# Transformer layer with cross-attention, causal rotary self-attention and four-bit gated feed-forward

A Trainium2 kernel in raw Bass, and a series of changes to it. Each change is traced through the code, then its result is given.

The kernel runs four phases in turn: cross-attention, per-head self-attention, a merge of the heads with the output projection and residual, and a gated feed-forward network. Each phase gives each engine that it uses its own program, and semaphores with counted thresholds order loads, matmuls, PSUM moves and stores. After cross-attention, tokens are handled in `NT` = 4 tiles of 512; self-attention steps through 8 head pairs per tile and stores its fp16 high and low parts of z to `z_scratch` in DRAM. In the merge the sync program reloads z and the residual rows, the tensor engine multiplies z by `wo_hi` and `wo_lo`, GpSimd adds `early.b_o` to the residual in `x2`, and the vector engine adds the projection and decodes weights in between. `x2` lies over `hqk_hi` and `early.second_z` over `hqk_lo`, so `load_for_merge` starts its loads only after the last key projection has filled its bank.

## The inputs

The reference program's inputs, by name, type and shape:

~~~text
x: float32 [32, 64, 512]
ctx_2048: float32 [32, 256, 512]
mask_BxSx4224_bf0: bool [32, 64, 1056]
L0_xattn_wq: float32 [512, 512]
L0_xattn_wk: float32 [512, 512]
L0_xattn_wv: float32 [512, 512]
L0_xattn_wo: float32 [512, 512]
L0_attn_W_Q: float32 [16, 512, 128]
L0_attn_b_Q: float32 [16, 128]
L0_attn_W_K: float32 [16, 512, 128]
L0_attn_b_K: float32 [16, 128]
L0_attn_W_V: float32 [16, 512, 128]
L0_attn_b_V: float32 [16, 128]
L0_attn_W_O: float32 [16, 128, 512]
L0_attn_b_O: float32 [512]
L0_ffn_gate_up_packed: int32 [2816, 64]
L0_ffn_gate_up_scales: float16 [4, 2816]
L0_ffn_down_packed: int32 [512, 176]
L0_ffn_down_scales: float16 [11, 512]
~~~

## The kernel

This version passes the check below. Parts that the changes do not touch are left out, as marked.

~~~python
from contextlib import ExitStack
import concourse.bass as bass
from concourse import mybir
F32 = mybir.dt.float32
F16 = mybir.dt.float16
I32 = mybir.dt.int32
ALU = mybir.AluOpType
ACT = mybir.ActivationFunctionType
P = 128
B, S, D = 32, 64, 512
KV = 256
TOK = B * S
TILE = 512
NT = TOK // TILE
TT = TILE // P
KD = D // P
HEADS, DH = 16, 128
HALF = DH // 2
PAIRS = HEADS // 2
FF = 1408
FB = FF // P
LN_EPS = 1e-5
RMS_EPS = 1e-6
LOWEST = -3.0e38
XS = 2.0 ** 8
WS = 2.0 ** 11
AS = 2.0 ** 6
XATTN_SCALE = float(D) ** -0.5
HEAD_SCALE = float(DH) ** -0.5
RSQRT_MAGIC = 0x5F3759DF
class Banks:
    def __init__(self, nc, ctx, name, before, body):
        self.filled = [ctx.enter_context(nc.semaphore(f"{name}_bank{b}_filled")) for b in range(8)]
        self.moved = [ctx.enter_context(nc.semaphore(f"{name}_bank{b}_moved")) for b in range(8)]
        self.ahead, self.uses, self.at = [0] * 8, [0] * 8, {}
        for unit, bank in before:
            self.at["before", unit] = (bank, self.ahead[bank])
            self.ahead[bank] += 1
        for unit, bank in body:
            self.at["body", unit] = (bank, self.uses[bank])
            self.uses[bank] += 1
# ... lines 42 to 46 left out
    def bank(self, t, unit):
        return self.place(t, unit)[0]
# ... lines 49 to 52 left out
    def wait_filled(self, eng, t, unit):
        bank, earlier = self.place(t, unit)
        eng.wait_ge(self.filled[bank], earlier + 1)
    def wait_moved(self, eng, t, unit):
        bank, earlier = self.place(t, unit)
        eng.wait_ge(self.moved[bank], earlier + 1)
# ... lines 59 to 69 left out
    def fills(self, ins, t, unit):
        ins.then_inc(self.filled[self.bank(t, unit)], 1)
    def moves(self, ins, t, unit):
        ins.then_inc(self.moved[self.bank(t, unit)], 1)
ROOT_STEPS = 2 + 9
RMS_STEPS = 1 + ROOT_STEPS
# ... lines 76 to 128 left out
HALF_TILE = 2 * P
NH = TOK // HALF_TILE
def xattn_phase(nc, psum, ident, x_rows, ctx_kv, ctx_t, wq, wk, wv, wo, identity, x1_rows, w_hi, w_lo, w_rows, xn, stat,
                head_weights, hqk_hi, hqk_lo):
    with ExitStack() as ctx:
        def sb(name, shape, dt):
            return ctx.enter_context(nc.sbuf_tensor("xa_" + name, shape, dt))
        def sem(name):
            return ctx.enter_context(nc.semaphore("xa_" + name))
# ... lines 138 to 176 left out
        def psum_of(t, unit, n=512):
            return psum[:, banks.bank(t, unit), 0:n]
        def rows_of(tensor, first, n):
            return tensor[first:first + n, :].rearrange("(b p) d -> p b d", p=P)
        def block_of(i):
            return slice(i * P, (i + 1) * P)
        block = ctx.enter_context(nc.Block())
        @block.sync
        def _(sp):
            def load_x(j):
                sp.dma_start(xn[:, 2 * (j % 2):2 * (j % 2) + 2, :], rows_of(x_rows, j * HALF_TILE, HALF_TILE)).then_inc(x_loaded[j % 2], 16)
            def load_weight(i, w):
                sp.dma_start(w_rows[:, i % 2, :].rearrange("p (b d) -> p b d", d=D), rows_of(w, 0, D)).then_inc(rows_loaded[i % 2], 16)
            def load_kv_t(j, p):
                sp.dma_start(kv_t[:, p, :, :, :], ctx_t[2 * j + p, :, :, :, :]).then_inc(kv_t_loaded[p], 16)
            def load_kv(j, p):
                sp.dma_start(kv[:, p, :, :], ctx_kv[2 * j + p, :, :, :]).then_inc(kv_loaded[p], 16)
            def load_residual(j):
                sp.dma_start(x1[:, j % 2, :, :], rows_of(x_rows, j * HALF_TILE, HALF_TILE)).then_inc(res_loaded[j % 2], 16)
            def load_head_rows(i):
                sp.dma_start(w_rows[:, i % 2, :], head_weights[block_of(i), :]).then_inc(rows_loaded[i % 2], 16)
# ... lines 198 to 215 left out
            for j in range(NH):
# ... lines 217 to 231 left out
                if j == NH - 2:
                    for n in range(2):
                        sp.wait_ge(x1_stored[n], 32)
                    for i in range(2):
                        banks.wait_filled(sp, *turned(NH - 1, i))
                    sp.dma_start(xn[:, :, :], rows_of(x1_rows, 0, TILE)).then_inc(first_x1_loaded, 16)
                if not last_tile:
                    for p in range(2):
# ... lines 240 to 245 left out
                for p in range(2):
                    banks.wait_moved(sp, j, ("out", p))
                    sp.dma_start(x1_rows[(2 * j + p) * P:(2 * j + p + 1) * P, :], x1[:, j % 2, p, :]).then_inc(x1_stored[j % 2], 16)
            sp.wait_ge(head_lo_done, NH)
            load_head_rows(NH + 1)
# ... lines 251 to 532 left out
class Sections:
    def __init__(self, nc, ctx, name, sections):
        self.filled = [ctx.enter_context(nc.semaphore(f"{name}_bank{b}_filled")) for b in range(8)]
        self.moved = [ctx.enter_context(nc.semaphore(f"{name}_bank{b}_moved")) for b in range(8)]
        self.uses = {s: [0] * 8 for s in sections}
        self.where = {}
        for s, units in sections.items():
            for unit, bank in units:
                self.where[unit] = (bank, self.uses[s][bank])
                self.uses[s][bank] += 1
    def bank(self, unit):
        return self.where[unit][0]
# ... lines 545 to 554 left out
    def wait_filled(self, eng, runs, unit):
        eng.wait_ge(self.filled[self.bank(unit)], self.earlier(runs, unit) + 1)
    def wait_moved(self, eng, runs, unit):
        eng.wait_ge(self.moved[self.bank(unit)], self.earlier(runs, unit) + 1)
    def fills(self, ins, unit):
        ins.then_inc(self.filled[self.bank(unit)], 1)
    def moves(self, ins, unit):
        ins.then_inc(self.moved[self.bank(unit)], 1)
HEADS_SMALL = 6
WO_STEP = 4
MERGE_BANKS = (4, 0)
class Early:
    def __init__(self, hqk_hi, hqk_lo):
        flat = hqk_lo[:, :, :].rearrange("p a n -> p (a n)")
        at = [0]
        def take(n):
            at[0] += n
            return flat[:, at[0] - n:at[0]]
        half = HEADS // 2
        self.x2 = hqk_hi[:, :, :].rearrange("p a n -> p (a n)").bitcast(F32).rearrange("p (b d) -> p b d", d=D)
        self.second_z = tuple(take(half * TILE).rearrange("p (h t) -> p h t", t=TILE) for _ in range(2))
        self.b_o = take(2 * D).bitcast(F32)
        self.codes = take(2 * GU).bitcast(I32)
        self.gu_scale_f16 = take(KD * 2 * FB)
        self.shift = take(2).bitcast(I32)
class EarlySems:
    def __init__(self, nc, ctx):
        self.z_loaded = ctx.enter_context(nc.semaphore("early_z_loaded"))
        self.x1_loaded = ctx.enter_context(nc.semaphore("early_x1_loaded"))
        self.b_loaded = ctx.enter_context(nc.semaphore("early_b_loaded"))
        self.small_loaded = ctx.enter_context(nc.semaphore("early_small_loaded"))
        self.codes_loaded = ctx.enter_context(nc.semaphore("early_codes_loaded"))
def codes_of(gu_codes, g):
    words = gu_codes[WORDS * g:WORDS * (g + 1), :]
    return words.unsqueeze(0).broadcast_to([8, WORDS, GU])
def merge_heads(pe, out, z, wo_hi, wo_lo, half, at):
    z_hi, z_lo = z
    n = HEADS // 2
    for i in range(n):
        head = half * n + i
        pe.matmul(out, z_hi[:, i, at], wo_hi[:, head, :], start=(head == 0), stop=False)
        pe.matmul(out, z_hi[:, i, at], wo_lo[:, head, :], start=False, stop=False)
        last = pe.matmul(out, z_lo[:, i, at], wo_hi[:, head, :], start=False, stop=(head == HEADS - 1))
    return last
def z_of(z_scratch, hi_or_lo, half, t):
    n = HEADS // 2
    return z_scratch[hi_or_lo, half * n:(half + 1) * n, :, bass.ds(t * TILE, TILE)].rearrange("h d t -> d h t")
def heads_phase(nc, psum, ident, x1_rows, xn, stat, head_weights, hqk_hi, hqk_lo, w_rows, b_q, b_k, b_v,
                rope_cos, rope_sin, causal, w_o, wo_hi, wo_lo, z_scratch, first_z, small_loaded_z_stored,
                early, early_sems, b_o, shifts, gu_scales, gu_codes):
    with ExitStack() as ctx:
        def sb(name, shape, dt):
            return ctx.enter_context(nc.sbuf_tensor("hd_" + name, shape, dt))
        def sem(name):
            return ctx.enter_context(nc.semaphore("hd_" + name))
        WIDE = HEADS * DH
        SEQS = TILE // S
        wv_hi, wv_lo = sb("wv_hi", [P, KD, WIDE], F16), sb("wv_lo", [P, KD, WIDE], F16)
        xt_hi, xt_lo = sb("xt_hi", [P, KD, TILE], F16), sb("xt_lo", [P, KD, TILE], F16)
        bias = sb("bias", [P, 2, 2, PAIRS], F32)
        bias_v = sb("bias_v", [P, HEADS], F32)
        cos, sin = sb("cos", [P, S], F32), sb("sin", [P, S], F32)
        mask = sb("mask", [P, S], F32)
        products = sb("products", [P, 2, 4, TILE], F32)
        rotated = sb("rotated", [P, 2, 2, TILE], F32)
        v = sb("v", [P, TT, 2 * DH], F32)
        probs = sb("probs", [P, SEQS, S], F32)
        probs_t = sb("probs_t", [P, 2, TT, P], F32)
        top, low_top = sb("top", [P, SEQS], F32), sb("low_top", [P, SEQS], F32)
        total, inv_total = sb("total", [P, SEQS], F32), sb("inv_total", [P, SEQS], F32)
        z_hi, z_lo = sb("z_hi", [P, 2, TILE], F16), sb("z_lo", [P, 2, TILE], F16)
        loaded = [sem("rows0_loaded"), sem("rows1_loaded")]
        w_hi_done, w_lo_done = sem("w_hi_done"), sem("w_lo_done")
# ... lines 628 to 637 left out
            "att": [("scores", 4), ("probs", 5), (("z", 0), 0), (("z", 1), 1)],
            "last": [("last_scores", 2), ("last_probs", 3), (("last_z", 0), 0), (("last_z", 1), 1)] +
                    [(("merge", i), MERGE_BANKS[0] + i) for i in range(TT)],
        })
        def psum_of(unit):
            return psum[:, banks.bank(unit), :]
        def rows_of(first):
            return x1_rows[first:first + TILE, :].rearrange("(b p) d -> p b d", p=P)
        class Step:
            def __init__(self, t, pair, turn_next=False, att=True, proj=True, last_tile=False):
                a, turns = t * PAIRS + pair, t + 1
                self.a, self.t, self.pair, self.next_pair = a, t, pair, (pair + 1) % PAIRS
                self.first_token = t * TILE
                self.turn_next, self.att, self.proj = turn_next, att, proj
                self.last_tile = last_tile
                self.turns = turns
                self.runs_scores = {"att": a}
                self.runs_turn = {"turn": turns, "proj": a + 1, "att": a}
                self.turns_now = turns + 1 if turn_next else turns
                g = a + 1
                self.runs_proj = {"turn": self.turns_now, "proj": g, "att": a if att else 0}
                self.runs_z = {"turn": self.turns_now, "proj": g + 1 if proj else g, "att": a}
                self.scores, self.probs, self.z = "scores", "probs", "z"
                if not proj:
                    self.runs_scores = self.runs_z
                    self.scores, self.probs, self.z = "last_scores", "last_probs", "last_z"
        def for_each_step(step):
            step(Step(0, -1, att=False))
            def tile(t, last_tile):
                for pair in range(PAIRS):
                    ends = pair == PAIRS - 1
                    step(Step(t, pair, turn_next=ends and not last_tile, proj=not (ends and last_tile), last_tile=last_tile))
            for t in range(NT):
                tile(t, t == NT - 1)
        block = ctx.enter_context(nc.Block())
        @block.sync
        def _(sp):
            for dst, src in ((cos, rope_cos), (sin, rope_sin), (mask, causal)):
                sp.dma_start(dst[:, :], src).then_inc(small_loaded_z_stored, 16)
            for w, b in enumerate((b_q, b_k)):
                sp.dma_start(bias[:, w, :, :], b).then_inc(small_loaded_z_stored, 16)
            sp.dma_start(bias_v[:, :], b_v).then_inc(small_loaded_z_stored, 16)
            for k in range(2, KD):
                sp.wait_ge(w_lo_done, k - 1)
                sp.dma_start(w_rows[:, k % 2, :], head_weights[(2 * KD + k) * P:(2 * KD + k + 1) * P, :]).then_inc(loaded[k % 2], 16)
            def load_first_z():
                sp.wait_ge(w_lo_done, KD + NT)
                sp.wait_ge(small_loaded_z_stored, 16 * (HEADS_SMALL + 2 * ((NT - 1) * PAIRS + WO_STEP + 1)))
                for half in range(2):
                    sp.dma_start(first_z[half], z_of(z_scratch, half, 0, 0)).then_inc(first_z_loaded, 16)
            def load_for_merge(last_proj):
                banks.wait_filled(sp, last_proj, ("k", 1))
                for half in range(2):
                    sp.dma_start(early.second_z[half], z_of(z_scratch, half, 1, 0)).then_inc(early_sems.z_loaded, 16)
                sp.dma_start(early.x2[:, 0:TT, :], rows_of(0)).then_inc(early_sems.x1_loaded, 16)
                sp.dma_start(early.b_o, b_o.broadcast_to([P, D])).then_inc(early_sems.b_loaded, 16)
                sp.dma_start(early.shift, shifts).then_inc(early_sems.small_loaded, 16)
                sp.dma_start(early.gu_scale_f16, gu_scales).then_inc(early_sems.small_loaded, 16)
                sp.dma_start(early.codes, codes_of(gu_codes, 0)).then_inc(early_sems.codes_loaded, 16)
            def load_wo(t):
                sp.wait_ge(w_lo_done, t + KD)
                sp.dma_start(w_rows[:, 0, :], w_o[:, t * (4 * D):(t + 1) * (4 * D)]).then_inc(loaded[0], 16)
            def step(s):
                if not s.att:
                    load_wo(0)
                    return
                if not s.proj:
                    load_for_merge({"turn": NT, "proj": s.a})
                if s.pair == 0 and not s.last_tile:
                    sp.wait_ge(xt_hi_done, s.t * KD + KD)
                    sp.dma_start(xn[:, :, :], rows_of(s.t * TILE + TILE)).then_inc(x_loaded, 16)
                for h in range(2):
                    banks.wait_moved(sp, s.runs_z, (s.z, h))
                for half, z in enumerate((z_hi, z_lo)):
                    sp.dma_start(z_scratch[half, s.pair * 2:s.pair * 2 + 2, :, s.first_token:s.first_token + TILE].rearrange("h d t -> d h t"),
                                 z[:, :, :]).then_inc(small_loaded_z_stored, 16)
                if s.pair == WO_STEP:
                    if s.last_tile:
                        load_first_z()
                    else:
                        load_wo(s.t + 1)
            for_each_step(step)
        @block.gpsimd
        def _(pool):
            def step(s):
                if not s.proj:
                    return
                for w in range(2):
                    banks.wait_moved(pool, s.runs_proj, ("qk"[w], 1))
                    pool.tensor_tensor(rotated[0:HALF, w, 0, :], products[0:HALF, w, 0, :], products[0:HALF, w, 2, :], ALU.subtract)
                    pool.tensor_tensor(rotated[HALF:P, w, 1, :], products[HALF:P, w, 1, :], products[HALF:P, w, 3, :],
                                       ALU.add).then_inc(pool_rotated, 1)
            for_each_step(step)
        @block.tensor
        def _(pe):
# ... lines 733 to 744 left out
            def project(s, w, half, turned=False):
                unit = ("qk"[w], half)
                banks.wait_room(pe, s.runs_proj, unit)
                pair = s.next_pair
                cols = slice(pair * DH + half * (WIDE // 2), pair * DH + half * (WIDE // 2) + DH)
                left = [(hqk_hi[:, w * KD + k, cols], hqk_lo[:, w * KD + k, cols]) for k in range(KD)]
                for k in range(KD):
# ... lines 752 to 820 left out
        def _(act):
            def first_halves(runs):
                for k in range(KD):
                    banks.wait_filled(act, runs, ("x", k))
                    act.activation(xt_hi[:, k, :], psum_of(("x", k)), ACT.Copy).then_inc(xt_hi_done, 1)
            first_halves({})
            for k in range(KD):
                if k >= 2:
                    act.wait_ge(loaded[k % 2], 16)
                act.activation(wv_hi[:, k, :], w_rows[:, k % 2, :], ACT.Copy, scale=WS).then_inc(w_hi_done, 1)
            def step(s):
                if s.turn_next:
                    first_halves(s.runs_turn)
                if s.att:
                    act.wait_ge(low_top_ready, s.a + 1)
                    for n in range(SEQS):
                        last = act.activation(probs[:, n, :], probs[:, n, :], ACT.Exp, bias=low_top[:, n:n + 1],
                                              scale=HEAD_SCALE, accum_out=total[:, n:n + 1])
                    last.then_inc(exp_done, 1)
                    banks.wait_filled(act, s.runs_scores, s.probs)
                    for n in range(2):
                        keys = slice(n * S, (n + 1) * S)
                        turned = psum_of(s.probs)[keys, :].rearrange("p (i h q) -> p h i q", h=2, q=S)
                        last = act.activation(probs_t[keys, :, :, keys], turned, ACT.Copy)
                    banks.moves(last, s.probs)
                    for h in range(2):
                        banks.wait_filled(act, s.runs_z, (s.z, h))
                        if h == 0:
                            act.wait_ge(small_loaded_z_stored, s.a * 32 + 16 * HEADS_SMALL)
                        act.activation(z_hi[:, h, :], psum_of((s.z, h)), ACT.Identity,
                                       bias=bias_v[:, s.pair * 2 + h:s.pair * 2 + h + 1]).then_inc(z_hi_done, 1)
                if s.proj:
                    for half in range(2):
                        unit = ("v", half)
                        banks.wait_filled(act, s.runs_proj, unit)
                        banks.moves(act.activation(v[:, 2 * half:2 * half + 2, :].rearrange("p i d -> p (i d)"), psum_of(unit), ACT.Copy,
                                                   scale=AS / (XS * WS)), unit)
                if s.pair == WO_STEP - 1:
                    act.wait_ge(loaded[0], s.t * 16 + 32)
                    act.activation(wo_hi[:, s.t * 4:s.t * 4 + 4, :].rearrange("p n m -> p (n m)"), w_rows[:, 0, :], ACT.Copy,
                                   scale=WS).then_inc(wo_hi_done, 1)
            act.wait_ge(bias_scaled, 2)
            act.wait_ge(zeros_set, 1)
            for_each_step(step)
        @block.vector
        def _(dve):
# ... lines 867 to 871 left out
            for k in range(KD):
                dve.wait_ge(w_hi_done, k + 1)
                dve.scalar_tensor_tensor(wv_lo[:, k, :], w_rows[:, k % 2, :], WS, wv_hi[:, k, :],
                                         ALU.mult, ALU.subtract).then_inc(w_lo_done, 1)
            dve.wait_ge(small_loaded_z_stored, 16 * HEADS_SMALL)
            dve.tensor_scalar(bias[:, :, :, :].rearrange("p a b q -> p (a b q)"), bias[:, :, :, :].rearrange("p a b q -> p (a b q)"),
                              XS * WS, None, ALU.mult).then_inc(bias_scaled, 1)
            dve.tensor_scalar(bias_v[:, :], bias_v[:, :], AS, None, ALU.mult).then_inc(bias_scaled, 1)
            dve.wait_ge(bias_scaled, 2)
            dve.memset(probs_t[:, :, :, :], 0.0).then_inc(zeros_set, 1)
            def by_sequence(ap):
                return ap.rearrange("p (s n) -> p s n", n=S)
            def table(t):
# ... lines 885 to 908 left out
            def step(s):
                if s.turn_next:
                    second_halves(s.runs_turn, s.turns)
                if s.att:
# ... lines 913 to 922 left out
                    dve.wait_ge(inv_done, s.a + 1)
                    dve.tensor_tensor(probs[:, :, :], probs[:, :, :], inv_total[:, :].unsqueeze(2).broadcast_to([P, SEQS, S]),
                                      ALU.mult).then_inc(probs_ready, 1)
                if s.proj:
                    rotate(s, 0)
                    rotate(s, 1)
                if s.att:
                    for h in range(2):
                        dve.wait_ge(z_hi_done, s.a * 2 + (h + 1))
                        banks.moves(dve.scalar_tensor_tensor(z_lo[:, h, :], psum_of((s.z, h)), bias_v[:, s.pair * 2 + h:s.pair * 2 + h + 1],
                                                             z_hi[:, h, :], ALU.add, ALU.subtract), (s.z, h))
            for_each_step(step)
ZW_UNSCALE = 1.0 / (AS * WS)
FS = 2.0 ** 6
HS = 1.0 / FS
FP4_AS_F16 = 2.0 ** 14
GU = 2 * FF
WORDS_DOWN = FF // 8
WORDS = 16
WHOLE = P
REST = (WORDS_DOWN - WHOLE) // 16
# ... lines 944 to 950 left out
def merge_phase(nc, psum, z_scratch, x1_rows, wo_hi, wo_lo, gu_codes, down_codes, down_scales,
                first_z, z_stored, early, early_sems, xn, stat, gu, gu_scale, down_hi, down_lo):
    with ExitStack() as ctx:
        def sb(name, shape, dt):
            return ctx.enter_context(nc.sbuf_tensor("mg_" + name, shape, dt))
        def sem(name):
            return ctx.enter_context(nc.semaphore("mg_" + name))
        z_pairs, x2 = (first_z, early.second_z), early.x2
        codes = early.codes, down_hi[:, :, :].rearrange("p b d -> p (b d)").bitcast(I32)
        shift, gu_scale_f16 = early.shift, early.gu_scale_f16
        down_c = sb("down_c", [P, 1 + REST, D], I32)
        down_scale = sb("down_scale", [P, 1 + REST, D], F16)
        PIECE, HALF_DOWN = 352, D // 2
        sign, magnitude = sb("sign", [P, PIECE], I32), sb("magnitude", [P, PIECE], I32)
        value = sb("value", [P, 2, PIECE], F32)
        gu_loaded = [sem("gu0_loaded"), sem("gu1_loaded")]
        down_loaded, step, gu_decoded = sem("down_loaded"), sem("step"), sem("gu_decoded")
        hi_done, lo_done, value_ready = sem("hi_done"), sem("lo_done"), sem("value_ready")
        x1_loaded, x1_ready = sem("x1_loaded"), sem("x1_ready")
        z_loaded = [sem("z0_loaded"), sem("z1_loaded")]
        z_used = [sem("z0_used"), sem("z1_used")]
        merged, added, ln_step, xn_ready = sem("merged"), sem("added"), sem("ln_step"), sem("xn_ready")
        def bank_of(t, i):
            return MERGE_BANKS[t % 2] + i
        block = ctx.enter_context(nc.Block())
        gu_jobs = [(g, slice(c, c + PIECE)) for g in range(KD) for c in range(0, GU, PIECE)]
        jobs = []
        for j in range(8 + REST):
            row, bit = (0, 4 * j) if j < 8 else (j - 7, 0)
            for c in range(0, D, HALF_DOWN):
                at = slice(c, c + HALF_DOWN)
                jobs.append((down_c[:, row, at], bit, down_scale[:, row, at], down_hi[:, j, at], down_lo[:, j, at]))
        SMALL, DOWN_LOADS = 2, 1 + 8 + 2 * REST
        @block.sync
        def _(sp):
            def load_z(t, half):
                for hi_or_lo, z in enumerate(z_pairs[half]):
                    sp.dma_start(z, z_of(z_scratch, hi_or_lo, half, t)).then_inc(z_loaded[half], 16)
            def load_x1(t):
                sp.dma_start(x2[:, t * TT:(t + 1) * TT, :],
                             x1_rows[t * TILE:(t + 1) * TILE, :].rearrange("(b p) d -> p b d", p=P)).then_inc(x1_loaded, 16)
            load_z(1, 0)
            sp.dma_start(codes[1], codes_of(gu_codes, 1)).then_inc(gu_loaded[1], 16)
            load_x1(1)
            sp.wait_ge(z_used[1], 1)
            load_z(1, 1)
            for t in range(2, NT):
                load_x1(t)
            sp.dma_start(down_c[:, 0, :], down_codes[0:WHOLE, :]).then_inc(down_loaded, 16)
            for g in range(8):
                sp.dma_start(down_scale[16 * g:16 * g + 16, 0, :], down_scales[g:g + 1, :].broadcast_to([16, D])).then_inc(down_loaded, 16)
            for q in range(REST):
                words = down_codes[WHOLE + 16 * q:WHOLE + 16 * q + 16, :]
                sp.dma_start(down_c[:, 1 + q, :], words.unsqueeze(0).broadcast_to([8, 16, D])).then_inc(down_loaded, 16)
                sp.dma_start(down_scale[:, 1 + q, :], down_scales[8 + q:9 + q, :].broadcast_to([P, D])).then_inc(down_loaded, 16)
            for t in range(2, NT):
                if t == NT - 1:
                    sp.wait_ge(z_stored, 16 * (HEADS_SMALL + 2 * NT * PAIRS))
                for half in range(2):
                    sp.wait_ge(z_used[half], t - 1 + half)
                    load_z(t, half)
        @block.gpsimd
        def _(pool):
            pool.wait_ge(early_sems.b_loaded, 16)
            pool.wait_ge(early_sems.x1_loaded, 16)
            for b in range(NT * TT):
                if b == TT:
                    pool.wait_ge(x1_loaded, 16 * (NT - 1))
                pool.tensor_tensor(x2[:, b, :], x2[:, b, :], early.b_o, ALU.add).then_inc(x1_ready, 1)
            for n, (_, _, _, hi, lo) in enumerate(jobs):
                pool.wait_ge(hi_done, n + 1)
                pool.tensor_tensor(lo, value[:, n % 2, 0:hi.shape[-1]], hi, ALU.subtract).then_inc(lo_done, 1)
        @block.tensor
        def _(pe):
            for t in range(NT):
                for half in range(2):
                    if t == 0 and half == 0:
                        continue
                    if t == 0:
                        pe.wait_ge(early_sems.z_loaded, 32)
                    else:
                        pe.wait_ge(z_loaded[half], 32 * t)
                    for i in range(TT):
                        if half == 0 and t >= 2:
                            pe.wait_ge(added, (t - 2) * TT + (i + 1))
                        last = merge_heads(pe, psum[:, bank_of(t, i), :], z_pairs[half], wo_hi, wo_lo, half, slice(i * P, (i + 1) * P))
                        if half == 1 and i < TT - 1:
                            last.then_inc(merged, 1)
                    last.then_inc(z_used[half], 1)
        @block.scalar
        def _(act):
            for g in range(2, KD):
                act.wait_ge(gu_decoded, g - 1)
                act.dma_start(codes[g % 2], codes_of(gu_codes, g)).then_inc(gu_loaded[g % 2], 16)
            for n, (_, _, _, hi, _) in enumerate(jobs):
                act.wait_ge(value_ready, n + 1)
                act.activation(hi, value[:, n % 2, 0:hi.shape[-1]], ACT.Copy).then_inc(hi_done, 1)
        @block.vector
        def _(dve):
# ... lines 1050 to 1054 left out
            def decode_gu(job):
                g, at = gu_jobs[job]
                if job == 0:
                    dve.wait_ge(early_sems.small_loaded, 16 * SMALL)
                    dve.tensor_scalar(gu_scale[:, :], gu_scale_f16, 1.0, None, ALU.mult)
                if at.start == 0:
                    if g == 0:
                        dve.wait_ge(early_sems.codes_loaded, 16)
                    else:
                        dve.wait_ge(gu_loaded[g % 2], 16 * ((g + 1) // 2))
# ... lines 1065 to 1073 left out
            def decode(job):
                if job == 0:
                    dve.wait_ge(down_loaded, 16 * DOWN_LOADS)
                    for q in range(REST):
                        last(dve.tensor_scalar(down_c[:, 1 + q, :], down_c[:, 1 + q, :], shift[:, 0:1], None, ALU.logical_shift_right))
# ... lines 1079 to 1090 left out
            def add(t, i):
                if i < TT - 1:
                    dve.wait_ge(merged, t * (TT - 1) + i + 1)
                else:
                    dve.wait_ge(z_used[1], t + 1)
                b = t * TT + i
                dve.wait_ge(x1_ready, b + 1)
                dve.scalar_tensor_tensor(x2[:, b, :], psum[:, bank_of(t, i), :], ZW_UNSCALE, x2[:, b, :], ALU.mult, ALU.add).then_inc(added, 1)
            pieces = len(gu_jobs) + len(jobs)
            share = -(-pieces // (NT * TT))
# ... lines 1101 to 1110 left out
def ffn_phase(nc, psum, ident, x2, xn, stat, gu, gu_scale, down_hi, down_lo, h_hi, h_lo, result, out_rows):
    with ExitStack() as ctx:
        def sb(name, shape, dt):
            return ctx.enter_context(nc.sbuf_tensor("ff_" + name, shape, dt))
        def sem(name):
            return ctx.enter_context(nc.semaphore("ff_" + name))
        UNITS, SLOTS = 2 * FB, 5
# ... lines 1118 to 1140 left out
        def _(sp):
            with nc.sync.Fori(0, NT) as t:
                for first, n in ((0, TT - 1), (TT - 1, 1)):
                    banks.wait_moved(sp, t, ("y", first + n - 1))
                    sp.nop(nofuse=True)
                    sp.dma_start(out_rows[bass.ds(t * TILE + first * P, n * P), :].rearrange("(b p) d -> p b d", p=P),
                                 result[:, first:first + n, :]).then_inc(out_stored, 16)
            sp.wait_ge(out_stored, 32 * NT)
        @block.gpsimd
        def _(pool):
            with nc.gpsimd.Fori(0, NT) as t:
                for b in range(FB + 2):
                    for u in (2 * b, 2 * b + 1) if b < FB else ():
                        for g in (2, 3):
                            banks.wait_moved(pool, t, (u, g))
                            pool.nop(nofuse=True)
                        pool.tensor_tensor(part[:, u % SLOTS, 0, :], part[:, u % SLOTS, 0, :], part[:, u % SLOTS, 1, :],
                                           ALU.add).then_inc(summed, 1)
                    if b >= 2:
                        pool.wait_ge(h_hi_done, t * FB + (b - 1))
                        pool.tensor_tensor(h_lo[:, b - 2, :], hidden[:, b % 2, :], h_hi[:, b - 2, :], ALU.subtract).then_inc(h_lo_done, 1)
        @block.tensor
        def _(pe):
            def turn_xn(t, nth):
                if t is not None:
                    pe.wait_ge(xn_ready, nth * TT)
                for k in range(KD):
                    banks.wait_room(pe, t, ("x", k))
                    for i in range(TT):
                        last = pe.transpose(psum_of(t, ("x", k))[:, block_of(i)], xn[:, i, block_of(k)], ident[:, :])
                    banks.fills(last, t, ("x", k))
            turn_xn(None, 0)
            for unit, _ in warm:
                last = pe.transpose(psum_of(None, unit)[:, 0:P], ident[:, :], ident[:, :])
                banks.fills(last, None, unit)
            def tile(t, last_tile):
                for k in range(KD):
                    banks.wait_moved_before(pe, t, ("x", k))
                for u in range(UNITS):
                    first = u % 2 * FF + u // 2 * P
                    for g in range(KD):
                        banks.wait_room(pe, t, (u, g))
                        pe.matmul(psum_of(t, (u, g)), gu[:, g, first:first + P], xt_hi[:, g, :], start=True, stop=False)
                        last = pe.matmul(psum_of(t, (u, g)), gu[:, g, first:first + P], xt_lo[:, g, :], start=False, stop=True)
                        banks.fills(last, t, (u, g))
                def down(i, blocks):
                    unit = ("y", i)
                    if 0 in blocks:
                        banks.wait_room(pe, t, unit)
                    for b in blocks:
                        if i == 0:
                            pe.wait_ge(h_lo_done, t * FB + (b + 1))
                        last = three_passes(pe, psum_of(t, unit), [(h_hi[:, b, block_of(i)], h_lo[:, b, block_of(i)])],
                                            [(down_hi[:, b, :], down_lo[:, b, :])], first=(b == 0), final=(b == FB - 1))
                    if FB - 1 in blocks:
                        banks.fills(last, t, unit)
                for blocks in (range(FB - 2), range(FB - 2, FB)):
                    down(0, blocks)
                    down(1, blocks)
                for i in range(2, TT):
                    if i == TT - 1 and not last_tile:
                        turn_xn(t, t + 1)
                    down(i, range(FB))
            with nc.tensor.Fori(0, NT - 1) as t:
                tile(t, False)
            tile(NT - 1, True)
# ... lines 1207 to 1255 left out
        def _(dve):
            def second_halves(t, nth):
                for k in range(KD):
                    dve.wait_ge(xt_hi_done, nth * KD + (k + 1))
                    banks.moves(dve.tensor_tensor(xt_lo[:, k, :], psum_of(t, ("x", k)), xt_hi[:, k, :], ALU.subtract), t, ("x", k))
            second_halves(None, 0)
            def tile(t, first_tile, last_tile):
                def scale_and_add(u):
                    for g in (2, 3):
                        banks.wait_filled(dve, t, (u, g))
                        banks.wait_moved(dve, t, (u, g - 2))
                        dve.nop(nofuse=True)
                        to = part[:, u % SLOTS, g - 2, :]
                        banks.moves(dve.scalar_tensor_tensor(to, psum_of(t, (u, g)), scale_of(u, g), to, ALU.mult, ALU.add), t, (u, g))
                def gated(b):
                    dve.wait_ge(summed, t * UNITS + (2 * b + 2))
                    dve.nop(nofuse=True)
                    if b >= 2:
                        dve.wait_ge(h_lo_done, t * FB + (b - 1))
                        dve.nop(nofuse=True)
                    dve.wait_ge(silu_done, t * FB + (b + 1))
                    dve.scalar_tensor_tensor(hidden[:, b % 2, :], part[:, (2 * b + 1) % SLOTS, 0, :], HS / XS, gate[:, b % 2, :],
                                             ALU.mult, ALU.mult).then_inc(hidden_done, 1)
                for b in range(FB + 1):
                    if b < FB:
                        scale_and_add(2 * b)
                        scale_and_add(2 * b + 1)
                    if b:
                        gated(b - 1)
                if not last_tile:
                    layernorm(dve, t, x2[:, bass.ds(t * TT + TT, TT), :], xn, stat, ln_step, xn_ready, by_code=True)
                    second_halves(t, t + 1)
                for part_, blocks in enumerate((range(TT - 1), range(TT - 1, TT))):
                    at = slice(blocks.start, blocks.stop)
                    dve.wait_ge(squares_done, t * TT + blocks.stop)
                    dve.nop(nofuse=True)
                    n = [part_ * RMS_STEPS]
                    def done(ins):
                        ins.then_inc(rms_step, 1)
                        n[0] += 1
                        dve.wait_ge(rms_step, t * (2 * RMS_STEPS) + n[0])
                    done(dve.tensor_scalar(rms["var"][:, at], squares[:, at], 1.0 / D, RMS_EPS, ALU.mult, ALU.add))
                    inverse_root(dve, {k: v[:, at] for k, v in rms.items()}, done)
                    if part_ == 0 and not first_tile:
                        dve.wait_ge(out_stored, t * 32)
                        dve.nop(nofuse=True)
                    for i in blocks:
                        banks.moves(dve.scalar_tensor_tensor(result[:, i, :], psum_of(t, ("y", i)), rms["y"][:, i:i + 1],
                                                             x2[:, bass.ds(t * TT + i, 1), :].rearrange("p a d -> p (a d)"),
                                                             ALU.mult, ALU.add), t, ("y", i))
            tile(0, True, False)
            with nc.vector.Fori(1, NT - 1) as t:
                tile(t, False, False)
            tile(NT - 1, False, True)
def whole_kernel(nc, x, ctx_2048, ctx_t, wq, wk, wv, wo, head_weights, b_q, b_k, b_v, w_o, b_o, gu_codes, gu_scales, down_codes,
                 down_scales, identity, causal, rope_cos, rope_sin, shifts, out):
    x1 = nc.dram_tensor("x1_scratch", (TOK, D), F32).ap()
    z = nc.dram_tensor("z_scratch", (2, HEADS, DH, TOK), F16).ap()
    with ExitStack() as ctx:
        psum = ctx.enter_context(nc.psum_tensor("psum", [P, 8, 512], F32))
        ident = ctx.enter_context(nc.sbuf_tensor("ident", [P, P], F32))
        z_stored = ctx.enter_context(nc.semaphore("z_stored"))
        def sb(name, shape, dt):
            return ctx.enter_context(nc.sbuf_tensor(name, shape, dt))
        wo_hi, wo_lo = sb("wo_hi", [P, HEADS, D], F16), sb("wo_lo", [P, HEADS, D], F16)
        xn, stat = sb("xn", [P, TT, D], F32), stat_buffers(sb)
        w_rows = sb("w_rows", [P, 2, HEADS * DH], F32)
        first_z = tuple(w_rows[:, i, :].bitcast(F16).rearrange("p (h t) -> p h t", t=TILE) for i in range(2))
        hqk_hi, hqk_lo = sb("hqk_hi", [P, 2 * KD, HEADS * DH], F16), sb("hqk_lo", [P, 2 * KD, HEADS * DH], F16)
        early, early_sems = Early(hqk_hi, hqk_lo), EarlySems(nc, ctx)
        xattn_phase(nc, psum, ident, x.rearrange("b s d -> (b s) d"), ctx_2048, ctx_t, wq, wk, wv, wo,
                    identity, x1, wo_hi, wo_lo, w_rows, xn, stat, head_weights, hqk_hi, hqk_lo)
        heads_phase(nc, psum, ident, x1, xn, stat, head_weights, hqk_hi, hqk_lo, w_rows, b_q, b_k, b_v,
                    rope_cos, rope_sin, causal, w_o, wo_hi, wo_lo, z, first_z, z_stored,
                    early, early_sems, b_o, shifts, gu_scales, gu_codes)
        gu, gu_scale = sb("gu", [P, KD, GU], F16), sb("gu_scale", [P, 2 * FB * KD], F32)
        down_hi, down_lo = sb("down_hi", [P, FB, D], F16), sb("down_lo", [P, FB, D], F16)
        merge_phase(nc, psum, z, x1, wo_hi, wo_lo, gu_codes, down_codes, down_scales,
                    first_z, z_stored, early, early_sems, xn, stat, gu, gu_scale, down_hi, down_lo)
        flat = hqk_lo[:, :, :].rearrange("p a n -> p (a n)")
        h_hi, h_lo = (flat[:, i * FB * TILE:(i + 1) * FB * TILE].rearrange("p (b t) -> p b t", t=TILE) for i in range(2))
        result = w_rows[:, 0, :].rearrange("p (b d) -> p b d", d=D)
        ffn_phase(nc, psum, ident, early.x2, xn, stat, gu, gu_scale, down_hi, down_lo, h_hi, h_lo, result, out.rearrange("b s d -> (b s) d"))
_INS = ["x", "ctx_2048", "ctx_t", "L0_xattn_wq", "L0_xattn_wk", "L0_xattn_wv", "L0_xattn_wo",
        "head_weights", "L0_attn_b_Q", "L0_attn_b_K", "L0_attn_b_V", "L0_attn_W_O", "L0_attn_b_O",
        "L0_ffn_gate_up_packed", "L0_ffn_gate_up_scales", "L0_ffn_down_packed", "L0_ffn_down_scales"]
def _constants():
    import numpy as np
    at = np.arange(P)
    causal = np.where(at[None, :S] <= at[:, None] % S, 0.0, -1.0e30).astype(np.float32)
    inv_freq = (1.0 / np.float32(10000.0) ** (np.arange(0, DH, 2, dtype=np.float32) / np.float32(DH))).astype(np.float32)
    freqs = np.outer(inv_freq, np.arange(S, dtype=np.float32)).astype(np.float32)
    unscale = np.float32(1.0 / (XS * WS))
    rope = {f"rope_{f.__name__}": np.tile(f(freqs).astype(np.float32) * unscale, (2, 1)) for f in (np.cos, np.sin)}
    shifts = (4 * (at // 16)).astype(np.int32)[:, None]
    return {"identity": np.eye(P, dtype=np.float32), "causal": causal, **rope, "shifts": shifts}
def _hidden_order():
    import numpy as np
    at = np.arange(P)
    whole = [8 * at + j for j in range(8)]
    rest = [8 * (WHOLE + 16 * q + at % 16) + at // 16 for q in range(REST)]
    return np.concatenate(whole + rest)
def _laid_out(name, inputs):
# ... lines 1359 to 1388 left out
def kernel(**inputs):
# ... lines 1390 to 1395 left out
    for name, a in [(n, _laid_out(n, inputs)) for n in _INS] + list(_constants().items()):
        a = _np.ascontiguousarray(a)
        arrays[f"in_{name}_dram"] = a
        args.append(nc.dram_tensor(f"in_{name}_dram", a.shape, _mybir.dt.from_np(a.dtype), kind="ExternalInput").ap())
    out = nc.dram_tensor("out_0_dram", (B, S, D), F32, kind="ExternalOutput").ap()
# ... lines 1401 to 1404 left out
~~~

## The check

Each version is built for the chip and then run in the instruction-level simulator with its race detector on. The run must end, and the outputs must be finite and agree with the reference within bounds. A version can fail by a data race (a PSUM bank conflict among them), a semaphore race, a deadlock, NaN or inf, wrong values, a read of memory that it has not written, or a refusal by the build. The simulator fills memory that was never written with NaN and refuses most reads of bytes that still belong to an earlier tile.

## Change 1, to the kernel above

~~~diff
--- before.py
+++ after.py
@@ -694,6 +694,8 @@
                 sp.dma_start(early.shift, shifts).then_inc(early_sems.small_loaded, 16)
                 sp.dma_start(early.gu_scale_f16, gu_scales).then_inc(early_sems.small_loaded, 16)
                 sp.dma_start(early.codes, codes_of(gu_codes, 0)).then_inc(early_sems.codes_loaded, 16)
+                for t in range(2):
+                    sp.dma_start(early.x2[:, t * TT:(t + 1) * TT, :], rows_of(t * TILE)).then_inc(early_sems.x1_loaded, 16)
             def load_wo(t):
                 sp.wait_ge(w_lo_done, t + KD)
                 sp.dma_start(w_rows[:, 0, :], w_o[:, t * (4 * D):(t + 1) * (4 * D)]).then_inc(loaded[0], 16)
~~~

The change appends to `load_for_merge` two loads that fill tiles 0 and 1 of `early.x2` and increment `early_sems.x1_loaded`, leaving the existing loads in place. Two things are to be checked: whether the GpSimd wait for 16 on `early_sems.x1_loaded` covers every write to tile 0 of `x2`, and whether the writes to tile 1, including `load_x1(1)`, are ordered with each other.

The older line `sp.dma_start(early.x2[:, 0:TT, :], rows_of(0))` adds 16 to `early_sems.x1_loaded`. At `t` = 0 the new loop writes the same four blocks of `hqk_hi` again and adds 16; at `t` = 1 it adds 16 more, 48 in all. Between the two tile 0 loads the sync program issues four other DMAs and waits for nothing.

The Trainium skill's page "DMA: Bandwidth & Descriptors" states that a later DMA on the same queue may finish its writes before an earlier one, and that a wait on the first one's semaphore is what orders them. The two writes of tile 0 therefore race. `pool.wait_ge(early_sems.x1_loaded, 16)` needs 16 of 48, so a load can land after `early.b_o` was added and put back rows without it.

Tile 1 also has two writers: the loop at `t` = 1 and `load_x1(1)`, which follows `load_z(1, 0)` and the `codes[1]` load in the merge's sync program with no wait ahead of it. The tile 0 pair is met first, because both its loads are issued inside `load_for_merge`.

Verdict: it fails with a data race.

Result: the version failed with a data race.

~~~text
RaceCondition: Single-core race (core 0)
WRITE(hqk_hi) without proper synchronization with prior op WRITE(hqk_hi) that updates early_x1_loaded to 16, but this WRITE only waited on early_x1_loaded >= 0. Both are SDMA packets (numbered per (queue, engine) ring, over the whole run, in the order their producers registered them): prior is packets on HWDGE queue of SP (qSPDynamicHW) engines 0,1,2,3,4,5,6,7,8,9,10,11,12,13,14,15 (#161 on engine 0); current is packets on HWDGE queue of SP (qSPDynamicHW) engines 0,1,2,3,4,5,6,7,8,9,10,11,12,13,14,15 (#166 on engine 0): same ring (engine 0), but no packet from #161 up to (not including) #166 c [cut]
[cut]
~~~

## Change 2, to the kernel above

~~~diff
--- before.py
+++ after.py
@@ -597,8 +597,7 @@
         last = pe.matmul(out, z_lo[:, i, at], wo_hi[:, head, :], start=False, stop=(head == HEADS - 1))
     return last
 def z_of(z_scratch, hi_or_lo, half, t):
-    n = HEADS // 2
-    return z_scratch[hi_or_lo, half * n:(half + 1) * n, :, bass.ds(t * TILE, TILE)].rearrange("h d t -> d h t")
+    return z_scratch[hi_or_lo, t, half, :, :, :]
 def heads_phase(nc, psum, ident, x1_rows, xn, stat, head_weights, hqk_hi, hqk_lo, w_rows, b_q, b_k, b_v,
                 rope_cos, rope_sin, causal, w_o, wo_hi, wo_lo, z_scratch, first_z, small_loaded_z_stored,
                 early, early_sems, b_o, shifts, gu_scales, gu_codes):
@@ -647,7 +646,6 @@
             def __init__(self, t, pair, turn_next=False, att=True, proj=True, last_tile=False):
                 a, turns = t * PAIRS + pair, t + 1
                 self.a, self.t, self.pair, self.next_pair = a, t, pair, (pair + 1) % PAIRS
-                self.first_token = t * TILE
                 self.turn_next, self.att, self.proj = turn_next, att, proj
                 self.last_tile = last_tile
                 self.turns = turns
@@ -689,11 +687,12 @@
                 banks.wait_filled(sp, last_proj, ("k", 1))
                 for half in range(2):
                     sp.dma_start(early.second_z[half], z_of(z_scratch, half, 1, 0)).then_inc(early_sems.z_loaded, 16)
-                sp.dma_start(early.x2[:, 0:TT, :], rows_of(0)).then_inc(early_sems.x1_loaded, 16)
                 sp.dma_start(early.b_o, b_o.broadcast_to([P, D])).then_inc(early_sems.b_loaded, 16)
                 sp.dma_start(early.shift, shifts).then_inc(early_sems.small_loaded, 16)
                 sp.dma_start(early.gu_scale_f16, gu_scales).then_inc(early_sems.small_loaded, 16)
                 sp.dma_start(early.codes, codes_of(gu_codes, 0)).then_inc(early_sems.codes_loaded, 16)
+                for t in range(2):
+                    sp.dma_start(early.x2[:, t * TT:(t + 1) * TT, :], rows_of(t * TILE)).then_inc(early_sems.x1_loaded, 16)
             def load_wo(t):
                 sp.wait_ge(w_lo_done, t + KD)
                 sp.dma_start(w_rows[:, 0, :], w_o[:, t * (4 * D):(t + 1) * (4 * D)]).then_inc(loaded[0], 16)
@@ -709,8 +708,8 @@
                 for h in range(2):
                     banks.wait_moved(sp, s.runs_z, (s.z, h))
                 for half, z in enumerate((z_hi, z_lo)):
-                    sp.dma_start(z_scratch[half, s.pair * 2:s.pair * 2 + 2, :, s.first_token:s.first_token + TILE].rearrange("h d t -> d h t"),
-                                 z[:, :, :]).then_inc(small_loaded_z_stored, 16)
+                    n = 2 * s.pair % (HEADS // 2)
+                    sp.dma_start(z_scratch[half, s.t, 2 * s.pair // (HEADS // 2), :, n:n + 2, :], z[:, :, :]).then_inc(small_loaded_z_stored, 16)
                 if s.pair == WO_STEP:
                     if s.last_tile:
                         load_first_z()
@@ -986,36 +985,39 @@
             def load_z(t, half):
                 for hi_or_lo, z in enumerate(z_pairs[half]):
                     sp.dma_start(z, z_of(z_scratch, hi_or_lo, half, t)).then_inc(z_loaded[half], 16)
+            def load_down():
+                sp.dma_start(down_c[:, 0, :], down_codes[0:WHOLE, :]).then_inc(down_loaded, 16)
+                for g in range(8):
+                    sp.dma_start(down_scale[16 * g:16 * g + 16, 0, :], down_scales[g:g + 1, :].broadcast_to([16, D])).then_inc(down_loaded, 16)
+                for q in range(REST):
+                    words = down_codes[WHOLE + 16 * q:WHOLE + 16 * q + 16, :]
+                    sp.dma_start(down_c[:, 1 + q, :], words.unsqueeze(0).broadcast_to([8, 16, D])).then_inc(down_loaded, 16)
+                    sp.dma_start(down_scale[:, 1 + q, :], down_scales[8 + q:9 + q, :].broadcast_to([P, D])).then_inc(down_loaded, 16)
             def load_x1(t):
                 sp.dma_start(x2[:, t * TT:(t + 1) * TT, :],
                              x1_rows[t * TILE:(t + 1) * TILE, :].rearrange("(b p) d -> p b d", p=P)).then_inc(x1_loaded, 16)
             load_z(1, 0)
             sp.dma_start(codes[1], codes_of(gu_codes, 1)).then_inc(gu_loaded[1], 16)
-            load_x1(1)
-            sp.wait_ge(z_used[1], 1)
-            load_z(1, 1)
-            for t in range(2, NT):
-                load_x1(t)
-            sp.dma_start(down_c[:, 0, :], down_codes[0:WHOLE, :]).then_inc(down_loaded, 16)
-            for g in range(8):
-                sp.dma_start(down_scale[16 * g:16 * g + 16, 0, :], down_scales[g:g + 1, :].broadcast_to([16, D])).then_inc(down_loaded, 16)
-            for q in range(REST):
-                words = down_codes[WHOLE + 16 * q:WHOLE + 16 * q + 16, :]
-                sp.dma_start(down_c[:, 1 + q, :], words.unsqueeze(0).broadcast_to([8, 16, D])).then_inc(down_loaded, 16)
-                sp.dma_start(down_scale[:, 1 + q, :], down_scales[8 + q:9 + q, :].broadcast_to([P, D])).then_inc(down_loaded, 16)
-            for t in range(2, NT):
-                if t == NT - 1:
+            for t in range(1, NT - 1):
+                sp.wait_ge(z_used[1], t)
+                load_z(t, 1)
+                load_x1(t + 1)
+                if t == NT - 2:
                     sp.wait_ge(z_stored, 16 * (HEADS_SMALL + 2 * NT * PAIRS))
-                for half in range(2):
-                    sp.wait_ge(z_used[half], t - 1 + half)
-                    load_z(t, half)
+                sp.wait_ge(z_used[0], t)
+                load_z(t + 1, 0)
+                if t == 1:
+                    load_down()
+            sp.wait_ge(z_used[1], NT - 1)
+            load_z(NT - 1, 1)
         @block.gpsimd
         def _(pool):
             pool.wait_ge(early_sems.b_loaded, 16)
-            pool.wait_ge(early_sems.x1_loaded, 16)
             for b in range(NT * TT):
-                if b == TT:
-                    pool.wait_ge(x1_loaded, 16 * (NT - 1))
+                if b == 0:
+                    pool.wait_ge(early_sems.x1_loaded, 32)
+                if b % TT == 0 and b >= 2 * TT:
+                    pool.wait_ge(x1_loaded, 16 * (b // TT - 1))
                 pool.tensor_tensor(x2[:, b, :], x2[:, b, :], early.b_o, ALU.add).then_inc(x1_ready, 1)
             for n, (_, _, _, hi, lo) in enumerate(jobs):
                 pool.wait_ge(hi_done, n + 1)
@@ -1310,7 +1312,7 @@
 def whole_kernel(nc, x, ctx_2048, ctx_t, wq, wk, wv, wo, head_weights, b_q, b_k, b_v, w_o, b_o, gu_codes, gu_scales, down_codes,
                  down_scales, identity, causal, rope_cos, rope_sin, shifts, out):
     x1 = nc.dram_tensor("x1_scratch", (TOK, D), F32).ap()
-    z = nc.dram_tensor("z_scratch", (2, HEADS, DH, TOK), F16).ap()
+    z = nc.dram_tensor("z_scratch", (2, NT, 2, DH, HEADS // 2, TILE), F16).ap()
     with ExitStack() as ctx:
         psum = ctx.enter_context(nc.psum_tensor("psum", [P, 8, 512], F32))
         ident = ctx.enter_context(nc.sbuf_tensor("ident", [P, P], F32))
~~~

The change regroups `z_scratch` by tile and half, moves tile 1's residual load into `load_for_merge`, and interleaves the remaining merge loads. Two things are to be checked: whether the stores in `heads_phase` and `z_of` address the same elements of `z_scratch`, and whether each GpSimd threshold on the shared `x1_loaded` proves that the tile of `x2` about to be read has landed.

A store writes `z_scratch[half, s.t, 2 * s.pair // (HEADS // 2), :, n:n + 2, :]`. Pairs 0 to 3 give half 0 at `n` = 0, 2, 4, 6, and pairs 4 to 7 give half 1. `z_of` reads all eight heads of one tile and half, and `merge_heads` takes them as head `half * n + i`, so both sides address the same elements.

Tiles 0 and 1 of `x2` raise `early_sems.x1_loaded` to 32, and the wait at `b == 0` takes that full count. Tiles 2 and 3 come from `load_x1(t + 1)` at `t` = 1 and 2, each adding 16 to one `x1_loaded`; GpSimd waits for 16 at block 8 and 32 at block 12.

Tile 3's load follows `sp.wait_ge(z_used[1], t)` with `t` = 2. The tensor engine reaches that count after its tile 1, while its waits on `added` begin at `t >= 2`. GpSimd need not have passed block 8, so both loads can be in flight. By the Trainium skill's page "DMA: Bandwidth & Descriptors", each engine posts its own +1: fifteen from tile 2 and one from tile 3 make 16 with tile 2 incomplete.

Verdict: it fails with a semaphore race.

Result: the version failed with a semaphore race.

~~~text
SemaphoreRace: SP (I-10276) increments semaphore 193:mg_x1_loaded from 16 to 32 and is not ordered after Pool (I-10297)'s wait for it >= 16, which can be met by SP (I-10254) (incremented it to 16) and also by this update: on hardware the wait may pass after either.
~~~

## Change 3, to the kernel above

~~~diff
--- before.py
+++ after.py
@@ -689,7 +689,6 @@
                 banks.wait_filled(sp, last_proj, ("k", 1))
                 for half in range(2):
                     sp.dma_start(early.second_z[half], z_of(z_scratch, half, 1, 0)).then_inc(early_sems.z_loaded, 16)
-                sp.dma_start(early.x2[:, 0:TT, :], rows_of(0)).then_inc(early_sems.x1_loaded, 16)
                 sp.dma_start(early.b_o, b_o.broadcast_to([P, D])).then_inc(early_sems.b_loaded, 16)
                 sp.dma_start(early.shift, shifts).then_inc(early_sems.small_loaded, 16)
                 sp.dma_start(early.gu_scale_f16, gu_scales).then_inc(early_sems.small_loaded, 16)
~~~

The change deletes from `load_for_merge` the load of tile 0 of `x1_rows` into `early.x2`. Two things are to be checked: whether `early_sems.x1_loaded` reaches the 16 that the GpSimd program of `merge_phase` waits for, and whether `x2[:, 0:TT, :]` holds the rows of tile 0 before `early.b_o` is added to it.

The deleted line carried `.then_inc(early_sems.x1_loaded, 16)`. The loads left in `load_for_merge` increment `z_loaded`, `b_loaded`, `small_loaded` and `codes_loaded`, and `load_x1` increments the merge's own `x1_loaded`, a different semaphore. The early count stays at 0, and `pool.wait_ge(early_sems.x1_loaded, 16)` stands ahead of GpSimd's whole loop.

GpSimd is parked there, so `x1_ready` stays 0. `add(0, 0)` on the vector engine waits for `x1_ready` 1, so `added` stays 0. The tensor engine finishes tiles 0 and 1, which wait only for z, and at `t` = 2, half 0 it waits for `added` 1. `z_used[0]` then holds 1, since tile 0 skips half 0. The sync program at `t` = 3 needs `z_used[0]` at 2. Every one of these programs waits, and the chain ends at a count that stays 0.

The rows are missing as well: `load_x1` covers tiles 1 to 3, blocks 4 to 15, and blocks 0 to 3 of `x2` lie over projection weights in `hqk_hi`. That fault is not reached, because GpSimd stops before its first read.

Verdict: it deadlocks.

Result: the version deadlocked.

~~~text
DeadlockException: Deadlock detected!
simulate(): machine quiescent with 64 timeline(s) still parked — deadlock:
  core 0 I-10278: parked on SemWait { wait: SyncWait { sync_type: semaphore, id: 197, ant_name: Some("mg_z0_used"), wait_mode: sem_ge_imm, wait_value: Some(2), wait_reg: None }, receive_overhead_ns: 0 }
  core 0 I-10287: parked on SemWait { wait: SyncWait { sync_type: semaphore, id: 102, ant_name: Some("early_x1_loaded"), wait_mode: sem_ge_imm, wait_value: Some(16), wait_reg: None }, receive_overhead_ns: 35 }
  core 0 I-10288: parked on DeviceAcquire { device: Engine { engine: Pool, component: WAIT_STAGE }, role: OTHER, parts: DeviceParts { mask: 65535, mode: 0 } }
  core 0 I-10289: parked on DeviceAcquire { device: Engine { engine: Pool, component: WAIT_STAGE }, role: OTHER, parts: DeviceParts { mask: 65535, mode: 0 } }
[cut]
~~~
